# A change to a kernel

A Trainium2 kernel in raw Bass. Each change is traced through the code before it is run; then its result is given, and at the end why.

## The inputs

From the reference program:

~~~python
kernel_name = 'mk_dlrm_tower_d1_rec_r8_1a3c7e'
~~~

The reference program's inputs, by name, type and shape:

~~~text
dense_ctx: float32 [1024, 16]
ids: int32 [1024, 32]
tbl_0: float32 [12500, 64]
tbl_1: float32 [1000, 64]
tbl_2: float32 [1250, 64]
tbl_3: float32 [12500, 64]
tbl_4: float32 [1250, 64]
tbl_5: float32 [1250, 64]
tbl_6: float32 [125000, 64]
tbl_7: float32 [1250, 64]
tbl_8: float32 [1250, 64]
tbl_9: float32 [1250, 64]
tbl_10: float32 [1250, 64]
tbl_11: float32 [1250, 64]
tbl_12: float32 [1250, 64]
tbl_13: float32 [125000, 64]
tbl_14: float32 [12500, 64]
tbl_15: float32 [1250, 64]
tbl_16: float32 [125000, 64]
tbl_17: float32 [1250, 64]
tbl_18: float32 [1250, 64]
tbl_19: float32 [1000, 64]
tbl_20: float32 [12500, 64]
tbl_21: float32 [12500, 64]
tbl_22: float32 [12500, 64]
tbl_23: float32 [1000, 64]
tbl_24: float32 [1250, 64]
tbl_25: float32 [1250, 64]
tbl_26: float32 [12500, 64]
tbl_27: float32 [1000, 64]
tbl_28: float32 [1000, 64]
tbl_29: float32 [1000, 64]
tbl_30: float32 [1250, 64]
tbl_31: float32 [1250, 64]
W_top1: float32 [512, 512]
b_top1: float32 [512]
W_top2: float32 [512, 256]
b_top2: float32 [256]
W_top3: float32 [256, 1]
L0_rec_kernel: float32 [64, 496, 64]
~~~

## The kernel

This version passes the check below.

~~~python
import concourse.bass as bass
from concourse import mybir
from contextlib import ExitStack
BATCH, FIELDS, EMBED, DENSE = 1024, 32, 64, 16
H1, H2 = 512, 256
P = 128
PAIRS = FIELDS * (FIELDS - 1) // 2
TILES = BATCH // P
QUARTERS = TILES // 2
QB = 2 * P
PACKS = FIELDS // 2
GROUP = 4
GROUPS = PACKS // GROUP
GW = 2 * GROUP * EMBED
W = 4 * P
RING = 12
XRING = 2 * PACKS
TRING = 3
ARING = 6
F_UNITS = [(k, j) for k in range(GROUP, PACKS) for j in range(k // GROUP)]
B_UNITS = [(g, part) for g in range(GROUPS) for part in range(2)]
NF, NBU = len(F_UNITS), len(B_UNITS)
BURST = 6
FRING = 2 * BURST
ROUNDS = NF // BURST
LAST = TILES * ROUNDS
CELLS = (
    ([(6, f) for f in range(6)] + [(0, 1)],
     [(7, f) for f in range(7)]),
    ([(2, 0), (2, 1), (2, 3)] + [(4, f) for f in range(4)],
     [(3, 0), (3, 1), (5, 4)] + [(5, f) for f in range(4)]),
)
NCELLS = 7
CW = NCELLS * EMBED
GROUP_SUMS = 2 * 2 * NCELLS
def passes(part, n):
    out = []
    for cell, (field, _) in enumerate(CELLS[part][n]):
        if out and out[-1][0] == field:
            out[-1][2] += 1
        else:
            out.append([field, cell, 1])
    return out
COL, GROUP_COLS, PACK_COLS, _at = {}, [], {}, 0
for _k in range(PACKS):
    if _k % GROUP == 0:
        _begin = _at
        for _part in range(2):
            COL[_k // GROUP, _part] = slice(_at, _at + CW)
            _at += CW
        GROUP_COLS.append(slice(_begin, _at))
    _begin = _at
    for _m in range(_k // GROUP * GROUP):
        COL["F", _k, _m] = slice(_at, _at + P)
        _at += P
    PACK_COLS[_k] = slice(_begin, _at)
KCOLS = _at
def z_slot(u, n):
    at = 2 * u + n
    return at % 3, at // 3
def units_of(t):
    feature = [("F", t, u) for u in range(NF)]
    batch = [("B", t, u) for u in range(NBU)]
    if t < 2:
        out = []
        for x in feature:
            k, j = F_UNITS[x[2]]
            if k % GROUP == 0 and j == 0:
                out += batch[2 * (k // GROUP - 1):2 * (k // GROUP)]
            out.append(x)
        return out + batch[-2:]
    if t < TILES - 1:
        every = NF // NBU
        return [x for n in range(NBU) for x in batch[n:n + 1] + feature[every * n:every * (n + 1)]]
    return [x for n in range(NBU) for x in batch[n:n + 1] + feature[n:n + 1]] + feature[NBU:]
UNITS = [x for t in range(TILES) for x in units_of(t)]
COUNT = {unit: n + 1 for n, unit in enumerate(UNITS)}
TILE_DONE = [max(COUNT["F", t, NF - 1], COUNT["B", t, NBU - 1]) for t in range(TILES)]
ROUND_DONE = [COUNT["F", r // ROUNDS, (r % ROUNDS + 1) * BURST - 1] for r in range(LAST)]
def first_use(p):
    t, k = divmod(p, PACKS)
    g = k // GROUP
    uses = [COUNT["F", t, F_UNITS.index((k, 0))]] if g else []
    return min(uses + [COUNT["B", t, 2 * g]]) - 1
def fills_of(t):
    base, begin = t * PACKS, t * (NF + NBU)
    groups = [tuple(range(base + g, base + g + GROUP)) for g in range(0, PACKS, GROUP)]
    if t == 0:
        return [(groups[0], 0)] + [((p,), first_use(p) - 1) for p in range(base + GROUP, base + PACKS)]
    if t == 1:
        pairs = [(p, p + 1) for p in range(base + GROUP, base + PACKS, 2)]
        return [(groups[0], begin - 2)] + [(pair, first_use(pair[0]) - 2) for pair in pairs]
    if t == 2:
        pairs = [(p, p + 1) for p in range(base + GROUP, base + PACKS, 2)]
        return [(groups[0], begin - 4)] + [(pair, begin + n) for pair, n in zip(pairs, (-1, 1, 5, 9, 15, 22))]
    if t == 3:
        return [(packs, begin + n) for packs, n in zip(groups, (-12, -4, 2, 12))]
    return [(packs, begin + (g - 2) * 8 - 4) for g, packs in enumerate(groups)]
FILLS = [(at, packs) for t in range(TILES) for packs, at in fills_of(t)]
FILL_OF = {p: j for j, (_, packs) in enumerate(FILLS) for p in packs}
TURN_LAG, PIECE_LAG, PIECE_STEP = 16, 24, 8
PIECES = 4
PIECE_BANKS = (2, 2, 2, 1)
PER_QUARTER = sum(PIECE_BANKS)
def schedule():
    at = []
    for n, unit in enumerate(UNITS):
        at.append((n, 2, unit))
    for j, (n, packs) in enumerate(FILLS):
        at.append((n, 1, ("fill", j)))
    for r in range(LAST - 1):
        at.append((min(ROUND_DONE[r] + (3 if r < 2 * ROUNDS else 8), len(UNITS)), 0.5 if r < 2 * ROUNDS else 0.8, ("sums", r)))
    for q in range(QUARTERS):
        done = 2 * (q + 1) * (NF + NBU)
        at.append((min(done + TURN_LAG, len(UNITS)), 0.3, ("turn", q)))
        if q < QUARTERS - 1:
            at += [(done + PIECE_LAG + PIECE_STEP * piece, 0.2, ("piece", q, piece)) for piece in range(PIECES)]
    return [x for _, _, x in sorted(at, key=lambda x: x[:2])]
SCHEDULE = schedule()
def piece_count(q, piece):
    return q * PER_QUARTER + sum(PIECE_BANKS[:piece + 1])
PREP_COUNT = {use: n + 1 for n, use in enumerate(x for x in SCHEDULE if x[0] in ("fill", "turn"))}
TURNS = [x for x in SCHEDULE if x[0] in ("F", "B", "piece")] + [("piece", QUARTERS - 1, piece) for piece in range(PIECES)]
TURN_OF = {who: a for a, who in enumerate(TURNS)}
def scalar_schedule():
    out, halves, units = [], [], 0
    for x in SCHEDULE:
        if x[0] in ("F", "B"):
            units += 1
            if halves and (units % 2 == 0 or x[1] == TILES - 1 and units % 4 == 1):
                out.append(halves.pop(0))
            if x[0] == "B":
                halves += [("half", x[1], x[2], n) for n in range(2)]
        else:
            if x[0] == "turn":
                out += halves
                halves = []
            out.append(x)
    return out
SCALAR_SCHEDULE = scalar_schedule()
def build(nc, ids, tables, kmat, dense, w1, b1, w2, b2, w3, sel, ident, y):
    fp32, i32 = mybir.dt.float32, mybir.dt.int32
    ALU, ACT = mybir.AluOpType, mybir.ActivationFunctionType
    ctx = ExitStack()
    with ctx:
        def sb(name, shape, dt=fp32):
            return ctx.enter_context(nc.sbuf_tensor(name, shape, dt))
        def sem(name):
            return ctx.enter_context(nc.semaphore(name))
        ids_sb = sb("ids_sb", [P, BATCH // P, FIELDS], i32)
        ident_sb = sb("ident_sb", [P, P])
        sel_sb = sb("sel_sb", [P, 62])
        w1_sb = sb("w1_sb", [P, 4, H1])
        w2_sb = sb("w2_sb", [P, H1 // P, H2])
        w3_sb = sb("w3_sb", [P, H2 // P])
        b1_sb = sb("b1_sb", [P, H1 // P])
        b2_sb = sb("b2_sb", [P, H2 // P])
        k_sb = sb("k_sb", [P, KCOLS])
        raw = sb("raw", [P, RING, GW])
        xt = sb("xt", [P, XRING, P])
        prod = sb("prod", [P, FRING, 2, W])
        prod_a = sb("prod_a", [P, ARING, 2, CW])
        zb = sb("zb", [P, TILES, P])
        zt = sb("zt", [P, 3, QB])
        zbt = sb("zbt", [P, QB])
        h1 = sb("h1", [P, H1 // P, QB])
        h2 = sb("h2", [P, H2 // P, QB])
        y_sb = sb("y_sb", [1, 2, QB])
        t_ps = ctx.enter_context(nc.psum_tensor("t_ps", [P, TRING, 2, W], fp32))
        prep_ps = ctx.enter_context(nc.psum_tensor("prep_ps", [P, W], fp32))
        z_ps = ctx.enter_context(nc.psum_tensor("z_ps", [P, W], fp32))
        ids_in, ident_in, sel_in, weights_in = sem("ids_in"), sem("ident_in"), sem("sel_in"), sem("weights_in")
        dense_in = sem("dense_in")
        group_in = [sem(f"group_in{g}") for g in range(GROUPS)]
        k_in = {k: sem(f"k_in{k}") for k in range(GROUP, PACKS)}
        gathered = [sem(f"gathered{s}") for s in range(RING * GROUP)]
        prep_done, prep_copied = sem("prep_done"), sem("prep_copied")
        t_done, prod_done, summed, z_copied = sem("t_done"), sem("prod_done"), sem("summed"), sem("z_copied")
        reduced = sem("reduced")
        layer_done, layer_copied = sem("layer_done"), sem("layer_copied")
        y_stored = [sem(f"y_stored{n}") for n in range(2)]
        block = ctx.enter_context(nc.Block())
        def slot_of(t, k):
            return (t * PACKS + k) % XRING
        def pack_copied(t, k):
            return PREP_COUNT["fill", FILL_OF[t * PACKS + k]]
        def nth(t, u):
            return t * NBU + u
        @block.sync
        def _(sp):
            sp.dma_start(ids_sb[:], ids).then_inc(ids_in, 16)
            sp.dma_start(sel_sb[:], sel).then_inc(sel_in, 16)
            for k in range(PACKS):
                if k == GROUP + 6:
                    sp.wait_ge(prep_done, PREP_COUNT["fill", FILL_OF[0]])
                if k >= 3 * GROUP:
                    sp.wait_ge(prep_done, PREP_COUNT["fill", FILL_OF[k - 2 * GROUP]])
                if k % GROUP == 0:
                    cols = GROUP_COLS[k // GROUP]
                    sp.dma_start(k_sb[:, cols], kmat[:, cols]).then_inc(group_in[k // GROUP], 16)
                if k >= GROUP:
                    cols = PACK_COLS[k]
                    sp.dma_start(k_sb[:, cols], kmat[:, cols]).then_inc(k_in[k], 16)
        @block.gpsimd
        def _(pool):
            pool.wait_ge(ids_in, 16)
            for p in range(TILES * PACKS):
                t, k = divmod(p, PACKS)
                n, at = divmod(p, GROUP)
                if n >= RING and at == 0:
                    pool.wait_ge(prod_done, COUNT["B", (n - RING) // GROUPS, 2 * ((n - RING) % GROUPS) + 1])
                for f in range(2):
                    begin = (2 * at + f) * EMBED
                    nc.gpsimd.indirect_dma_start(
                        raw[:, n % RING, begin:begin + EMBED], None, tables[2 * k + f],
                        bass.IndirectOffsetOnAxis(ap=ids_sb[:, t, 2 * k + f:2 * k + f + 1], axis=0),
                    ).then_inc(gathered[n % RING * GROUP + at], 16)
        @block.scalar
        def _(act):
            act.dma_start(ident_sb[:], ident).then_inc(ident_in, 16)
            act.dma_start(zb[:, :, GROUPS * GROUP_SUMS:P], dense).then_inc(dense_in, 16)
            def load_weights():
                for dst, src in ((w1_sb, w1), (w2_sb, w2), (w3_sb, w3), (b1_sb, b1), (b2_sb, b2)):
                    act.dma_start(dst[:], src).then_inc(weights_in, 16)
            def copy_fill(j):
                act.wait_ge(prep_done, PREP_COUNT["fill", j])
                packs = FILLS[j][1]
                t, n = packs[0] // PACKS, len(packs)
                if t >= 2:
                    act.wait_ge(prod_done, TILE_DONE[t - 2])
                s = packs[0] % XRING
                nc.scalar.activation(xt[:, s:s + n, :], prep_ps[:, 0:n * P], ACT.Copy).then_inc(prep_copied, 1)
            def copy_turned(q):
                act.wait_ge(prep_done, PREP_COUNT["turn", q])
                if q:
                    act.wait_ge(layer_done, piece_count(q - 1, 1))
                nc.scalar.activation(zbt[:], prep_ps[:, 0:QB], ACT.Copy).then_inc(prep_copied, 1)
            def copy_z(t):
                q, half = divmod(t, 2)
                act.wait_ge(summed, (t + 1) * ROUNDS)
                if q:
                    act.wait_ge(layer_done, piece_count(q - 1, 1))
                nc.scalar.activation(zt[:, :, half * P:(half + 1) * P], z_ps[:, 0:3 * P], ACT.Copy).then_inc(z_copied, 1)
            def sum_half(t, u, n):
                g, part = B_UNITS[u]
                own = nth(t, u) % ARING
                act.wait_ge(prod_done, COUNT["B", t, u])
                begin = g * GROUP_SUMS + (2 * part + n) * NCELLS
                for f in range(NCELLS):
                    cells = prod_a[:, own, n, f * EMBED:(f + 1) * EMBED]
                    last = nc.scalar.activation(cells, cells, ACT.Copy, accum_out=zb[:, t, begin + f:begin + f + 1])
                if n:
                    last.then_inc(reduced, 1)
            def copy_layer(q, piece):
                slot = TURN_OF["piece", q, piece] % TRING
                if q == 0 and piece == 0:
                    act.wait_ge(weights_in, 80)
                for n in range(PIECE_BANKS[piece]):
                    act.wait_ge(layer_done, piece_count(q, piece) - PIECE_BANKS[piece] + n + 1)
                    if piece < 2:
                        m = 2 * piece + n
                        nc.scalar.activation(h1[:, m, :], t_ps[:, slot, n, 0:QB], ACT.Relu,
                                             bias=b1_sb[:, m:m + 1]).then_inc(layer_copied, 1)
                    elif piece == 2:
                        nc.scalar.activation(h2[:, n, :], t_ps[:, slot, n, 0:QB], ACT.Relu,
                                             bias=b2_sb[:, n:n + 1]).then_inc(layer_copied, 1)
                    else:
                        if q >= 2:
                            act.wait_ge(y_stored[q % 2], 16 * (q // 2))
                        nc.scalar.activation(y_sb[:, q % 2, :], t_ps[0:1, slot, 0, 0:QB],
                                             ACT.Copy).then_inc(layer_copied, 1)
                if piece == PIECES - 1:
                    act.wait_ge(layer_copied, piece_count(q, piece))
                    act.dma_start(y[:, q * QB:(q + 1) * QB], y_sb[:, q % 2, :]).then_inc(y_stored[q % 2], 16)
            for x in SCALAR_SCHEDULE:
                if x[0] == "fill":
                    copy_fill(x[1])
                elif x[0] == "half":
                    sum_half(*x[1:])
                elif x[0] == "turn":
                    copy_turned(x[1])
                elif x[0] == "piece":
                    copy_layer(*x[1:])
                elif x[0] == "sums" and x[1] % ROUNDS == ROUNDS - 1:
                    copy_z(x[1] // ROUNDS)
                    if x[1] == ROUNDS - 1:
                        load_weights()
            copy_z(TILES - 1)
            for piece in range(PIECES):
                copy_layer(QUARTERS - 1, piece)
            for n in range(2):
                act.wait_ge(y_stored[n], 16 * QUARTERS // 2)
        @block.vector
        def _(dve):
            def feature_multiply(t, u):
                r = t * ROUNDS + u // BURST
                slot, own, here = TURN_OF["F", t, u] % TRING, (t * NF + u) % FRING, slot_of(t, F_UNITS[u][0])
                if r >= 2 and u % BURST == 0:
                    dve.wait_ge(summed, r - 1)
                dve.wait_ge(t_done, COUNT["F", t, u])
                nc.vector.tensor_tensor(prod[:, own].rearrange("p n (m b) -> p (n m) b", b=P),
                                        t_ps[:, slot].rearrange("p n (m b) -> p (n m) b", b=P),
                                        xt[:, here:here + 1, :].broadcast_to([P, 2 * GROUP, P]),
                                        ALU.mult).then_inc(prod_done, 1)
            def batch_multiply(t, u):
                g, part = B_UNITS[u]
                out = prod_a[:, nth(t, u) % ARING]
                product = t_ps[:, TURN_OF["B", t, u] % TRING]
                rows = raw[:, (t * GROUPS + g) % RING, :]
                if nth(t, u) >= ARING:
                    dve.wait_ge(reduced, nth(t, u) - ARING + 1)
                dve.wait_ge(t_done, COUNT["B", t, u])
                def cells_times(cell, cells, fields):
                    cols = slice(cell * EMBED, (cell + cells) * EMBED)
                    return nc.vector.tensor_tensor(
                        out[:, :, cols], product[:, :, cols],
                        rows[:, fields * EMBED:(fields + cells) * EMBED].unsqueeze(1).broadcast_to([P, 2, cells * EMBED]),
                        ALU.mult)
                if part == 0:
                    cells_times(0, 6, 0)
                    cell, other = slice(6 * EMBED, CW), rows[:, EMBED:7 * EMBED].rearrange(
                        "p (c w) -> p c w", w=EMBED)[:, 0:6:5, :]
                else:
                    cells_times(0, 2, 0)
                    cells_times(3, 4, 0)
                    cell, other = slice(2 * EMBED, 3 * EMBED), rows[:, 3 * EMBED:5 * EMBED].rearrange(
                        "p (c w) -> p c w", w=EMBED)
                nc.vector.tensor_tensor(out[:, :, cell], product[:, :, cell], other, ALU.mult).then_inc(prod_done, 1)
            for kind, t, u in UNITS:
                if kind == "F":
                    feature_multiply(t, u)
                else:
                    batch_multiply(t, u)
        @block.tensor
        def _(pe):
            def take_turn(a):
                if a >= TRING:
                    who = TURNS[a - TRING]
                    if who[0] == "piece":
                        pe.wait_ge(layer_copied, piece_count(*who[1:]))
                    else:
                        pe.wait_ge(prod_done, COUNT[who])
                return a % TRING
            def feature_transform(t, u):
                k, j = F_UNITS[u]
                slot = take_turn(TURN_OF["F", t, u])
                pe.wait_ge(prep_copied, pack_copied(t, k))
                if t == 0:
                    pe.wait_ge(k_in[k], 16)
                for i in range(GROUP):
                    cols, x = COL["F", k, GROUP * j + i], slot_of(t, GROUP * j + i)
                    for n in range(2):
                        rows = slice(n * EMBED, (n + 1) * EMBED)
                        last = nc.tensor.matmul(t_ps[:, slot, n, i * P:(i + 1) * P], k_sb[rows, cols], xt[rows, x, :],
                                                start=True, stop=True)
                last.then_inc(t_done, 1)
            def batch_transform(t, u):
                g, part = B_UNITS[u]
                product = t_ps[:, take_turn(TURN_OF["B", t, u])]
                pe.wait_ge(prep_copied, pack_copied(t, GROUP * g + GROUP - 1))
                if t == 0:
                    pe.wait_ge(group_in[g], 16)
                for x in range(2):
                    for n in range(2):
                        todo, rows = passes(part, n), slice(n * EMBED, (n + 1) * EMBED)
                        if x < len(todo):
                            field, cell, cells = todo[x]
                            begin = COL[g, part].start + cell * EMBED
                            last = nc.tensor.matmul(product[:, n, cell * EMBED:(cell + cells) * EMBED],
                                                    xt[rows, slot_of(t, GROUP * g + field // 2), :],
                                                    k_sb[rows, begin:begin + cells * EMBED], start=True, stop=True)
                last.then_inc(t_done, 1)
            def transpose_fill(j):
                if PREP_COUNT["fill", j] > 1:
                    pe.wait_ge(prep_copied, PREP_COUNT["fill", j] - 1)
                for n, p in enumerate(FILLS[j][1]):
                    group, at = divmod(p, GROUP)
                    pe.wait_ge(gathered[group % RING * GROUP + at], 32 * (group // RING + 1))
                    last = nc.tensor.transpose(prep_ps[:, n * P:(n + 1) * P],
                                               raw[:, group % RING, at * P:(at + 1) * P], ident_sb[:])
                last.then_inc(prep_done, 1)
            def turn_sums(q):
                pe.wait_ge(prep_copied, PREP_COUNT["turn", q] - 1)
                pe.wait_ge(reduced, 2 * (q + 1) * NBU)
                if q == 0:
                    pe.wait_ge(dense_in, 16)
                for half in range(2):
                    last = nc.tensor.transpose(prep_ps[:, half * P:(half + 1) * P], zb[:, 2 * q + half, :], ident_sb[:])
                last.then_inc(prep_done, 1)
            def feature_sums(r):
                t, at = divmod(r, ROUNDS)
                pe.wait_ge(prod_done, ROUND_DONE[r])
                if r == 0:
                    pe.wait_ge(sel_in, 16)
                if at == 0 and t:
                    pe.wait_ge(z_copied, t)
                three = [(u, n) for u in range(at * BURST, (at + 1) * BURST) for n in range(2)]
                for x in range(0, len(three), 3):
                    for u, n in three[x:x + 3]:
                        group, pos = z_slot(u, n)
                        weights, src = sel_sb[:, 30 - 2 * pos:62 - 2 * pos], prod[:, (t * NF + u) % FRING, n, :]
                        nc.tensor.matmul(z_ps[32 * group:32 * group + 32, 0:3 * P], weights, src[:, 0:3 * P],
                                         start=(pos == 0), stop=(pos == 15))
                        last = nc.tensor.matmul(z_ps[3 * 32:P, group * P:(group + 1) * P], weights, src[:, 3 * P:W],
                                                start=(pos == 0 and group == 0), stop=(pos == 15 and group == 2))
                last.then_inc(summed, 1)
            def z_part(q, m, part, half=None):
                slot, n = TURN_OF["piece", q, m // 2] % TRING, m % 2
                cols = slice(0, QB) if half is None else slice(half * P, (half + 1) * P)
                z = zt[:, part, cols] if part < 3 else zbt[:, cols]
                return nc.tensor.matmul(t_ps[:, slot, n, cols], w1_sb[:, part, m * P:(m + 1) * P], z,
                                        start=(part == 3), stop=(part == 2 and half != 0))
            def last_layers(q):
                pe.wait_ge(prep_copied, PREP_COUNT["turn", q])
                pe.wait_ge(z_copied, TILES - 1)
                for piece in range(2):
                    take_turn(TURN_OF["piece", q, piece])
                    for m in (2 * piece, 2 * piece + 1):
                        z_part(q, m, 3)
                        for part in range(3):
                            z_part(q, m, part, 0)
                feature_sums(LAST - 1)
                pe.wait_ge(z_copied, TILES)
                for m in range(H1 // P):
                    for part in range(3):
                        last = z_part(q, m, part, 1)
                    last.then_inc(layer_done, 1)
                for piece in range(2, PIECES):
                    layer(q, piece)
            def layer(q, piece):
                slot = take_turn(TURN_OF["piece", q, piece])
                if piece == 0:
                    pe.wait_ge(z_copied, 2 * q + 2)
                    pe.wait_ge(prep_copied, PREP_COUNT["turn", q])
                    if q == 0:
                        pe.wait_ge(weights_in, 80)
                if piece < 2:
                    for m in (2 * piece, 2 * piece + 1):
                        for part in (3, 0, 1, 2):
                            last = z_part(q, m, part)
                        last.then_inc(layer_done, 1)
                elif piece == 2:
                    for n in range(2):
                        for t in range(H1 // P):
                            if n == 0:
                                pe.wait_ge(layer_copied, q * PER_QUARTER + t + 1)
                            last = nc.tensor.matmul(t_ps[:, slot, n, 0:QB], w2_sb[:, t, n * P:(n + 1) * P], h1[:, t, :],
                                                    start=(t == 0), stop=(t == H1 // P - 1))
                        last.then_inc(layer_done, 1)
                else:
                    for t in range(H2 // P):
                        pe.wait_ge(layer_copied, q * PER_QUARTER + H1 // P + t + 1)
                        last = nc.tensor.matmul(t_ps[0:1, slot, 0, 0:QB], w3_sb[:, t:t + 1], h2[:, t, :],
                                                start=(t == 0), stop=(t == H2 // P - 1))
                    last.then_inc(layer_done, 1)
            pe.wait_ge(ident_in, 16)
            for x in SCHEDULE:
                if x[0] == "fill":
                    transpose_fill(x[1])
                elif x[0] == "F":
                    feature_transform(*x[1:])
                elif x[0] == "B":
                    batch_transform(*x[1:])
                elif x[0] == "sums":
                    feature_sums(x[1])
                elif x[0] == "turn":
                    turn_sums(x[1])
                else:
                    layer(*x[1:])
            last_layers(QUARTERS - 1)
def kernel(dense_ctx, ids, W_top1, b_top1, W_top2, b_top2, W_top3, L0_rec_kernel, **tables):
    import numpy as np
    import concourse.bacc as bacc
    from concourse.bass_utils import run_bass_kernel_spmd
    def pair(i, j):
        return i * (2 * FIELDS - 1 - i) // 2 + (j - i - 1)
    k_epf = np.ascontiguousarray(np.asarray(L0_rec_kernel).transpose(2, 1, 0))
    w1 = np.asarray(W_top1)
    kmat = np.zeros((P, KCOLS), k_epf.dtype)
    w1_rows = np.zeros((4, P, H1), w1.dtype)
    sel = np.zeros((P, 62), np.float32)
    sel[:EMBED, 30] = 1
    sel[EMBED:, 31] = 1
    for u, (k, j) in enumerate(F_UNITS):
        for n in range(2):
            group, pos = z_slot(u, n)
            for i in range(GROUP):
                begin = COL["F", k, GROUP * j + i].start
                tile, row = (i, 32 * group + 2 * pos) if i < 3 else (group, 3 * 32 + 2 * pos)
                for c in range(2):
                    p = pair(2 * (GROUP * j + i) + n, 2 * k + c)
                    kmat[n * EMBED:(n + 1) * EMBED, begin + c * EMBED:begin + (c + 1) * EMBED] = k_epf[:, p]
                    w1_rows[tile, row + c] = w1[p]
    for g, part in B_UNITS:
        for n in range(2):
            rows, base = slice(n * EMBED, (n + 1) * EMBED), 2 * GROUP * g
            for cell, (field, other) in enumerate(CELLS[part][n]):
                p = pair(base + min(field, other), base + max(field, other))
                begin = COL[g, part].start + cell * EMBED
                kmat[rows, begin:begin + EMBED] = k_epf[:, p] if field < other else k_epf[:, p].T
                w1_rows[3, g * GROUP_SUMS + (2 * part + n) * NCELLS + cell] = w1[p]
    w1_rows[3, GROUPS * GROUP_SUMS:] = w1[PAIRS:]
    def tiles(a):
        a = np.asarray(a)
        return np.ascontiguousarray(a.reshape(-1, P, a.shape[1]).transpose(1, 0, 2))
    arrays = {
        "ids": tiles(ids),
        "kmat": kmat,
        "dense": tiles(dense_ctx),
        "w1": np.ascontiguousarray(w1_rows.transpose(1, 0, 2)),
        "b1": np.ascontiguousarray(np.asarray(b_top1).reshape(-1, P).T),
        "w2": tiles(W_top2),
        "b2": np.ascontiguousarray(np.asarray(b_top2).reshape(-1, P).T),
        "w3": np.ascontiguousarray(np.asarray(W_top3).reshape(-1, P).T),
        "sel": sel,
        "ident": np.eye(P, dtype=np.float32),
    }
    for f in range(FIELDS):
        arrays[f"tbl_{f}"] = np.ascontiguousarray(tables[f"tbl_{f}"])
    nc = bacc.Bacc("TRN2", target_bir_lowering=False, num_devices=1)
    aps = {n: nc.dram_tensor(n, a.shape, mybir.dt.from_np(a.dtype), kind="ExternalInput").ap()
           for n, a in arrays.items()}
    y = nc.dram_tensor("y", (1, BATCH), mybir.dt.float32, kind="ExternalOutput").ap()
    build(nc, tables=[aps.pop(f"tbl_{f}") for f in range(FIELDS)], y=y, **aps)
    r = run_bass_kernel_spmd(nc, [arrays], core_ids=[0])
    return r.results[0]["y"].reshape(BATCH, 1)
~~~

## The check

Each version is built for the chip and then run in the instruction-level simulator with its race detector on. The run must end, and the outputs must be finite and agree with the reference within bounds. A version can fail by a data race, a semaphore race, a deadlock, NaN or inf, wrong values, a read of memory that it has not written, or a refusal by the build. The simulator fills memory that was never written with NaN and refuses most reads of bytes that still belong to an earlier tile. The race detector takes semaphore waits and drains, with what follows from them, as order. Queue order serves between TensorE's matmuls and transposes, except in the row-tile case below; on another engine it does not order a compute instruction's write after an earlier compute instruction's read, whatever the distance. It also counts as data races, when nothing orders them, two engines on one PSUM bank and 32-partition quadrant, reads included; two matmuls from different row tiles of one tiling mode into one bank and quadrant; and two Pool instructions in which different Q7 cores both read or both write the same 16 partitions, the cores being counted from each operand's start partition. A wait on an engine's compute instruction covers its earlier compute instructions. Most reads of SBUF or PSUM bytes last written under another tensor's name are refused, padding included.

## Change 1, to the kernel above

~~~diff
--- before.py
+++ after.py
@@ -16,14 +16,18 @@
 RING = 12
 XRING = 2 * PACKS
 TRING = 3
-ARING = 6
-F_UNITS = [(k, j) for k in range(GROUP, PACKS) for j in range(k // GROUP)]
+ARING = 7
+_UNITS = [(k, j) for k in range(GROUP, PACKS) for j in range(k // GROUP)]
+CROSS_UNITS = _UNITS[1::3]
+F_UNITS = [x for n, x in enumerate(_UNITS) if n % 3 != 1]
 B_UNITS = [(g, part) for g in range(GROUPS) for part in range(2)]
-NF, NBU = len(F_UNITS), len(B_UNITS)
-BURST = 6
+NF, NC, NBU = len(F_UNITS), len(CROSS_UNITS), len(B_UNITS)
+NU = NF + NC + NBU
+BURST = 4
 FRING = 2 * BURST
 ROUNDS = NF // BURST
 LAST = TILES * ROUNDS
+ZBLOCKS = 2
 CELLS = (
     ([(6, f) for f in range(6)] + [(0, 1)],
      [(7, f) for f in range(7)]),
@@ -50,40 +54,54 @@
             _at += CW
         GROUP_COLS.append(slice(_begin, _at))
     _begin = _at
-    for _m in range(_k // GROUP * GROUP):
-        COL["F", _k, _m] = slice(_at, _at + P)
-        _at += P
+    for _j in range(_k // GROUP):
+        if (_k, _j) in CROSS_UNITS:
+            COL["C", _k, _j] = slice(_at, _at + W)
+            _at += W
+        else:
+            for _m in range(GROUP * _j, GROUP * (_j + 1)):
+                COL["F", _k, _m] = slice(_at, _at + P)
+                _at += P
     PACK_COLS[_k] = slice(_begin, _at)
 KCOLS = _at
-def z_slot(u, n):
-    at = 2 * u + n
-    return at % 3, at // 3
+def z_slot(u, n, half):
+    at = (2 * u + n) * 2 + half
+    return at % 4, at // 4
 def units_of(t):
     feature = [("F", t, u) for u in range(NF)]
+    cross = [("C", t, u) for u in range(NC)]
     batch = [("B", t, u) for u in range(NBU)]
     if t < 2:
-        out = []
-        for x in feature:
-            k, j = F_UNITS[x[2]]
-            if k % GROUP == 0 and j == 0:
-                out += batch[2 * (k // GROUP - 1):2 * (k // GROUP)]
-            out.append(x)
-        return out + batch[-2:]
+        return sorted(batch + cross + feature, key=last_pack)
+    mixed = [x for n in range(NC) for x in (cross[n], feature[2 * n], batch[n], feature[2 * n + 1])]
     if t < TILES - 1:
-        every = NF // NBU
-        return [x for n in range(NBU) for x in batch[n:n + 1] + feature[every * n:every * (n + 1)]]
-    return [x for n in range(NBU) for x in batch[n:n + 1] + feature[n:n + 1]] + feature[NBU:]
+        return mixed
+    return [x for n in range(NC) for x in (cross[n], batch[n], feature[n])] + feature[NC:]
+def last_pack(unit):
+    kind, t, u = unit
+    if kind == "B":
+        return GROUP * B_UNITS[u][0] + GROUP - 1
+    return F_UNITS[u][0] if kind == "F" else CROSS_UNITS[u][0]
 UNITS = [x for t in range(TILES) for x in units_of(t)]
 COUNT = {unit: n + 1 for n, unit in enumerate(UNITS)}
-TILE_DONE = [max(COUNT["F", t, NF - 1], COUNT["B", t, NBU - 1]) for t in range(TILES)]
+TILE_DONE = [NU * (t + 1) for t in range(TILES)]
 ROUND_DONE = [COUNT["F", r // ROUNDS, (r % ROUNDS + 1) * BURST - 1] for r in range(LAST)]
 def first_use(p):
     t, k = divmod(p, PACKS)
-    g = k // GROUP
-    uses = [COUNT["F", t, F_UNITS.index((k, 0))]] if g else []
-    return min(uses + [COUNT["B", t, 2 * g]]) - 1
+    return min(COUNT[unit] for unit in units_of(t) if last_pack(unit) >= k) - 1 if t < 2 else None
+def group_free(t, g):
+    return max([COUNT["B", t, 2 * g + 1]] + [COUNT["C", t, u] for u, (_, j) in enumerate(CROSS_UNITS) if j == g])
+def vector_sums(unit):
+    kind, t, u = unit
+    if kind == "B":
+        return ()
+    return (0, 1) if u % VSTEP == 0 else (1,)
+VSTEP = 4
+SIDE = [x for x in UNITS if x[0] != "F"]
+NTH = {unit: n for n, unit in enumerate(SIDE)}
+VECTOR_COUNT = {x: n + 1 for n, x in enumerate((*unit, n) for unit in SIDE for n in vector_sums(unit))}
 def fills_of(t):
-    base, begin = t * PACKS, t * (NF + NBU)
+    base, begin = t * PACKS, t * NU
     groups = [tuple(range(base + g, base + g + GROUP)) for g in range(0, PACKS, GROUP)]
     if t == 0:
         return [(groups[0], 0)] + [((p,), first_use(p) - 1) for p in range(base + GROUP, base + PACKS)]
@@ -99,6 +117,7 @@
 FILLS = [(at, packs) for t in range(TILES) for packs, at in fills_of(t)]
 FILL_OF = {p: j for j, (_, packs) in enumerate(FILLS) for p in packs}
 TURN_LAG, PIECE_LAG, PIECE_STEP = 16, 24, 8
+SUMS_LAG = 5
 PIECES = 4
 PIECE_BANKS = (2, 2, 2, 1)
 PER_QUARTER = sum(PIECE_BANKS)
@@ -109,9 +128,9 @@
     for j, (n, packs) in enumerate(FILLS):
         at.append((n, 1, ("fill", j)))
     for r in range(LAST - 1):
-        at.append((min(ROUND_DONE[r] + (3 if r < 2 * ROUNDS else 8), len(UNITS)), 0.5 if r < 2 * ROUNDS else 0.8, ("sums", r)))
+        at.append((min(ROUND_DONE[r] + (3 if r < 2 * ROUNDS else SUMS_LAG), len(UNITS)), 0.5 if r < 2 * ROUNDS else 0.8, ("sums", r)))
     for q in range(QUARTERS):
-        done = 2 * (q + 1) * (NF + NBU)
+        done = 2 * (q + 1) * NU
         at.append((min(done + TURN_LAG, len(UNITS)), 0.3, ("turn", q)))
         if q < QUARTERS - 1:
             at += [(done + PIECE_LAG + PIECE_STEP * piece, 0.2, ("piece", q, piece)) for piece in range(PIECES)]
@@ -120,24 +139,33 @@
 def piece_count(q, piece):
     return q * PER_QUARTER + sum(PIECE_BANKS[:piece + 1])
 PREP_COUNT = {use: n + 1 for n, use in enumerate(x for x in SCHEDULE if x[0] in ("fill", "turn"))}
-TURNS = [x for x in SCHEDULE if x[0] in ("F", "B", "piece")] + [("piece", QUARTERS - 1, piece) for piece in range(PIECES)]
+TURNS = [x for x in SCHEDULE if x[0] in ("F", "C", "B", "piece")] + [("piece", QUARTERS - 1, piece) for piece in range(PIECES)]
 TURN_OF = {who: a for a, who in enumerate(TURNS)}
 def scalar_schedule():
-    out, halves, units = [], [], 0
+    out, banks, units = [], [], 0
     for x in SCHEDULE:
-        if x[0] in ("F", "B"):
+        if x[0] in ("F", "C", "B"):
             units += 1
-            if halves and (units % 2 == 0 or x[1] == TILES - 1 and units % 4 == 1):
-                out.append(halves.pop(0))
-            if x[0] == "B":
-                halves += [("half", x[1], x[2], n) for n in range(2)]
+            if banks and units % 8 in HALF_AT:
+                out.append(banks.pop(0))
+            if x[0] != "F":
+                banks += [("sum", *x, n) for n in range(2) if n not in vector_sums(x)]
         else:
             if x[0] == "turn":
-                out += halves
-                halves = []
+                out += banks
+                banks = []
             out.append(x)
     return out
+HALF_AT = (0, 1, 2, 4, 5, 6)
 SCALAR_SCHEDULE = scalar_schedule()
+SCALAR_COUNT = {x[1:]: n + 1 for n, x in enumerate(x for x in SCALAR_SCHEDULE if x[0] == "sum")}
+def tile_sums(t, counts):
+    return max(n for x, n in counts.items() if x[1] <= t)
+def side_cells(unit):
+    kind, _, u = unit
+    if kind == "C":
+        return 2 * GROUP, P + u * 4 * GROUP
+    return NCELLS, B_UNITS[u][0] * GROUP_SUMS + 2 * B_UNITS[u][1] * NCELLS
 def build(nc, ids, tables, kmat, dense, w1, b1, w2, b2, w3, sel, ident, y):
     fp32, i32 = mybir.dt.float32, mybir.dt.int32
     ALU, ACT = mybir.AluOpType, mybir.ActivationFunctionType
@@ -159,10 +187,10 @@
         raw = sb("raw", [P, RING, GW])
         xt = sb("xt", [P, XRING, P])
         prod = sb("prod", [P, FRING, 2, W])
-        prod_a = sb("prod_a", [P, ARING, 2, CW])
-        zb = sb("zb", [P, TILES, P])
-        zt = sb("zt", [P, 3, QB])
-        zbt = sb("zbt", [P, QB])
+        prod_a = sb("prod_a", [P, ARING, 2, W])
+        zb = sb("zb", [P, TILES, 2 * P])
+        zt = sb("zt", [P, ZBLOCKS, QB])
+        zbt = sb("zbt", [P, 2, QB])
         h1 = sb("h1", [P, H1 // P, QB])
         h2 = sb("h2", [P, H2 // P, QB])
         y_sb = sb("y_sb", [1, 2, QB])
@@ -176,7 +204,7 @@
         gathered = [sem(f"gathered{s}") for s in range(RING * GROUP)]
         prep_done, prep_copied = sem("prep_done"), sem("prep_copied")
         t_done, prod_done, summed, z_copied = sem("t_done"), sem("prod_done"), sem("summed"), sem("z_copied")
-        reduced = sem("reduced")
+        scalar_summed, vector_summed = sem("scalar_summed"), sem("vector_summed")
         layer_done, layer_copied = sem("layer_done"), sem("layer_copied")
         y_stored = [sem(f"y_stored{n}") for n in range(2)]
         block = ctx.enter_context(nc.Block())
@@ -184,8 +212,6 @@
             return (t * PACKS + k) % XRING
         def pack_copied(t, k):
             return PREP_COUNT["fill", FILL_OF[t * PACKS + k]]
-        def nth(t, u):
-            return t * NBU + u
         @block.sync
         def _(sp):
             sp.dma_start(ids_sb[:], ids).then_inc(ids_in, 16)
@@ -208,7 +234,7 @@
                 t, k = divmod(p, PACKS)
                 n, at = divmod(p, GROUP)
                 if n >= RING and at == 0:
-                    pool.wait_ge(prod_done, COUNT["B", (n - RING) // GROUPS, 2 * ((n - RING) % GROUPS) + 1])
+                    pool.wait_ge(prod_done, group_free(*divmod(n - RING, GROUPS)))
                 for f in range(2):
                     begin = (2 * at + f) * EMBED
                     nc.gpsimd.indirect_dma_start(
@@ -234,23 +260,22 @@
                 act.wait_ge(prep_done, PREP_COUNT["turn", q])
                 if q:
                     act.wait_ge(layer_done, piece_count(q - 1, 1))
-                nc.scalar.activation(zbt[:], prep_ps[:, 0:QB], ACT.Copy).then_inc(prep_copied, 1)
+                nc.scalar.activation(zbt[:].rearrange("p n b -> p (n b)"), prep_ps[:], ACT.Copy).then_inc(prep_copied, 1)
             def copy_z(t):
                 q, half = divmod(t, 2)
                 act.wait_ge(summed, (t + 1) * ROUNDS)
                 if q:
                     act.wait_ge(layer_done, piece_count(q - 1, 1))
-                nc.scalar.activation(zt[:, :, half * P:(half + 1) * P], z_ps[:, 0:3 * P], ACT.Copy).then_inc(z_copied, 1)
-            def sum_half(t, u, n):
-                g, part = B_UNITS[u]
-                own = nth(t, u) % ARING
-                act.wait_ge(prod_done, COUNT["B", t, u])
-                begin = g * GROUP_SUMS + (2 * part + n) * NCELLS
-                for f in range(NCELLS):
-                    cells = prod_a[:, own, n, f * EMBED:(f + 1) * EMBED]
-                    last = nc.scalar.activation(cells, cells, ACT.Copy, accum_out=zb[:, t, begin + f:begin + f + 1])
-                if n:
-                    last.then_inc(reduced, 1)
+                nc.scalar.activation(zt[:, :, half * P:(half + 1) * P], z_ps[:, 0:ZBLOCKS * P], ACT.Copy).then_inc(z_copied, 1)
+            def sum_bank(*who):
+                unit, n = who[:3], who[3]
+                cells, begin = side_cells(unit)
+                act.wait_ge(prod_done, COUNT[unit])
+                for f in range(cells):
+                    product = prod_a[:, NTH[unit] % ARING, n, f * EMBED:(f + 1) * EMBED]
+                    at = begin + n * cells + f
+                    last = nc.scalar.activation(product, product, ACT.Copy, accum_out=zb[:, unit[1], at:at + 1])
+                last.then_inc(scalar_summed, 1)
             def copy_layer(q, piece):
                 slot = TURN_OF["piece", q, piece] % TRING
                 if q == 0 and piece == 0:
@@ -275,8 +300,8 @@
             for x in SCALAR_SCHEDULE:
                 if x[0] == "fill":
                     copy_fill(x[1])
-                elif x[0] == "half":
-                    sum_half(*x[1:])
+                elif x[0] == "sum":
+                    sum_bank(*x[1:])
                 elif x[0] == "turn":
                     copy_turned(x[1])
                 elif x[0] == "piece":
@@ -302,14 +327,31 @@
                                         t_ps[:, slot].rearrange("p n (m b) -> p (n m) b", b=P),
                                         xt[:, here:here + 1, :].broadcast_to([P, 2 * GROUP, P]),
                                         ALU.mult).then_inc(prod_done, 1)
+            def side_slot(unit):
+                n = NTH[unit]
+                if n >= ARING:
+                    there = [SCALAR_COUNT[(*SIDE[n - ARING], bank)] for bank in range(2)
+                             if bank not in vector_sums(SIDE[n - ARING])]
+                    if there:
+                        dve.wait_ge(scalar_summed, max(there))
+                dve.wait_ge(t_done, COUNT[unit])
+                return prod_a[:, n % ARING], t_ps[:, TURN_OF[unit] % TRING]
+            def cross_multiply(t, u):
+                out, product = side_slot(("C", t, u))
+                rows = raw[:, (t * GROUPS + CROSS_UNITS[u][1]) % RING, :]
+                nc.vector.tensor_tensor(out, product, rows.unsqueeze(1).broadcast_to([P, 2, W]),
+                                        ALU.mult).then_inc(prod_done, 1)
+            def vector_sum(unit, n):
+                cells, begin = side_cells(unit)
+                dve.wait_ge(prod_done, COUNT[unit])
+                nc.vector.tensor_reduce(zb[:, unit[1], begin + n * cells:begin + (n + 1) * cells],
+                                        prod_a[:, NTH[unit] % ARING, n, 0:cells * EMBED].rearrange(
+                                            "p (c w) -> p c w", w=EMBED),
+                                        mybir.AxisListType.X, ALU.add).then_inc(vector_summed, 1)
             def batch_multiply(t, u):
                 g, part = B_UNITS[u]
-                out = prod_a[:, nth(t, u) % ARING]
-                product = t_ps[:, TURN_OF["B", t, u] % TRING]
+                out, product = side_slot(("B", t, u))
                 rows = raw[:, (t * GROUPS + g) % RING, :]
-                if nth(t, u) >= ARING:
-                    dve.wait_ge(reduced, nth(t, u) - ARING + 1)
-                dve.wait_ge(t_done, COUNT["B", t, u])
                 def cells_times(cell, cells, fields):
                     cols = slice(cell * EMBED, (cell + cells) * EMBED)
                     return nc.vector.tensor_tensor(
@@ -326,11 +368,18 @@
                     cell, other = slice(2 * EMBED, 3 * EMBED), rows[:, 3 * EMBED:5 * EMBED].rearrange(
                         "p (c w) -> p c w", w=EMBED)
                 nc.vector.tensor_tensor(out[:, :, cell], product[:, :, cell], other, ALU.mult).then_inc(prod_done, 1)
-            for kind, t, u in UNITS:
+            due = []
+            for unit in UNITS:
+                kind, t, u = unit
                 if kind == "F":
                     feature_multiply(t, u)
+                elif kind == "C":
+                    cross_multiply(t, u)
                 else:
                     batch_multiply(t, u)
+                for who in due:
+                    vector_sum(*who)
+                due = [(unit, n) for n in vector_sums(unit)] if kind != "F" else []
         @block.tensor
         def _(pe):
             def take_turn(a):
@@ -370,6 +419,17 @@
                                                     xt[rows, slot_of(t, GROUP * g + field // 2), :],
                                                     k_sb[rows, begin:begin + cells * EMBED], start=True, stop=True)
                 last.then_inc(t_done, 1)
+            def cross_transform(t, u):
+                k, j = CROSS_UNITS[u]
+                product = t_ps[:, take_turn(TURN_OF["C", t, u])]
+                pe.wait_ge(prep_copied, pack_copied(t, k))
+                if t == 0:
+                    pe.wait_ge(k_in[k], 16)
+                for n in range(2):
+                    rows = slice(n * EMBED, (n + 1) * EMBED)
+                    last = nc.tensor.matmul(product[:, n, :], xt[rows, slot_of(t, k), :], k_sb[rows, COL["C", k, j]],
+                                            start=True, stop=True)
+                last.then_inc(t_done, 1)
             def transpose_fill(j):
                 if PREP_COUNT["fill", j] > 1:
                     pe.wait_ge(prep_copied, PREP_COUNT["fill", j] - 1)
@@ -381,11 +441,15 @@
                 last.then_inc(prep_done, 1)
             def turn_sums(q):
                 pe.wait_ge(prep_copied, PREP_COUNT["turn", q] - 1)
-                pe.wait_ge(reduced, 2 * (q + 1) * NBU)
+                pe.wait_ge(scalar_summed, tile_sums(2 * q + 1, SCALAR_COUNT))
+                pe.wait_ge(vector_summed, tile_sums(2 * q + 1, VECTOR_COUNT))
                 if q == 0:
                     pe.wait_ge(dense_in, 16)
-                for half in range(2):
-                    last = nc.tensor.transpose(prep_ps[:, half * P:(half + 1) * P], zb[:, 2 * q + half, :], ident_sb[:])
+                for part in range(2):
+                    for half in range(2):
+                        begin = part * QB + half * P
+                        last = nc.tensor.transpose(prep_ps[:, begin:begin + P],
+                                                   zb[:, 2 * q + half, part * P:(part + 1) * P], ident_sb[:])
                 last.then_inc(prep_done, 1)
             def feature_sums(r):
                 t, at = divmod(r, ROUNDS)
@@ -394,35 +458,35 @@
                     pe.wait_ge(sel_in, 16)
                 if at == 0 and t:
                     pe.wait_ge(z_copied, t)
-                three = [(u, n) for u in range(at * BURST, (at + 1) * BURST) for n in range(2)]
-                for x in range(0, len(three), 3):
-                    for u, n in three[x:x + 3]:
-                        group, pos = z_slot(u, n)
-                        weights, src = sel_sb[:, 30 - 2 * pos:62 - 2 * pos], prod[:, (t * NF + u) % FRING, n, :]
-                        nc.tensor.matmul(z_ps[32 * group:32 * group + 32, 0:3 * P], weights, src[:, 0:3 * P],
-                                         start=(pos == 0), stop=(pos == 15))
-                        last = nc.tensor.matmul(z_ps[3 * 32:P, group * P:(group + 1) * P], weights, src[:, 3 * P:W],
-                                                start=(pos == 0 and group == 0), stop=(pos == 15 and group == 2))
+                for u in range(at * BURST, (at + 1) * BURST):
+                    for n in range(2):
+                        for half in range(2):
+                            group, pos = z_slot(u, n, half)
+                            last = nc.tensor.matmul(z_ps[32 * group:32 * group + 32, 0:ZBLOCKS * P],
+                                                    sel_sb[:, 30 - 2 * pos:62 - 2 * pos],
+                                                    prod[:, (t * NF + u) % FRING, n, half * QB:(half + 1) * QB],
+                                                    start=(pos == 0), stop=(pos == 15))
                 last.then_inc(summed, 1)
             def z_part(q, m, part, half=None):
                 slot, n = TURN_OF["piece", q, m // 2] % TRING, m % 2
                 cols = slice(0, QB) if half is None else slice(half * P, (half + 1) * P)
-                z = zt[:, part, cols] if part < 3 else zbt[:, cols]
+                z = zt[:, part, cols] if part < ZBLOCKS else zbt[:, part - ZBLOCKS, cols]
                 return nc.tensor.matmul(t_ps[:, slot, n, cols], w1_sb[:, part, m * P:(m + 1) * P], z,
-                                        start=(part == 3), stop=(part == 2 and half != 0))
+                                        start=(part == ZBLOCKS), stop=(part == ZBLOCKS - 1 and half != 0))
             def last_layers(q):
                 pe.wait_ge(prep_copied, PREP_COUNT["turn", q])
                 pe.wait_ge(z_copied, TILES - 1)
                 for piece in range(2):
                     take_turn(TURN_OF["piece", q, piece])
                     for m in (2 * piece, 2 * piece + 1):
-                        z_part(q, m, 3)
-                        for part in range(3):
+                        for part in range(ZBLOCKS, 4):
+                            z_part(q, m, part)
+                        for part in range(ZBLOCKS):
                             z_part(q, m, part, 0)
                 feature_sums(LAST - 1)
                 pe.wait_ge(z_copied, TILES)
                 for m in range(H1 // P):
-                    for part in range(3):
+                    for part in range(ZBLOCKS):
                         last = z_part(q, m, part, 1)
                     last.then_inc(layer_done, 1)
                 for piece in range(2, PIECES):
@@ -436,7 +500,7 @@
                         pe.wait_ge(weights_in, 80)
                 if piece < 2:
                     for m in (2 * piece, 2 * piece + 1):
-                        for part in (3, 0, 1, 2):
+                        for part in (2, 3, 0, 1):
                             last = z_part(q, m, part)
                         last.then_inc(layer_done, 1)
                 elif piece == 2:
@@ -459,6 +523,8 @@
                     transpose_fill(x[1])
                 elif x[0] == "F":
                     feature_transform(*x[1:])
+                elif x[0] == "C":
+                    cross_transform(*x[1:])
                 elif x[0] == "B":
                     batch_transform(*x[1:])
                 elif x[0] == "sums":
@@ -483,14 +549,20 @@
     sel[EMBED:, 31] = 1
     for u, (k, j) in enumerate(F_UNITS):
         for n in range(2):
-            group, pos = z_slot(u, n)
             for i in range(GROUP):
+                group, pos = z_slot(u, n, i // 2)
                 begin = COL["F", k, GROUP * j + i].start
-                tile, row = (i, 32 * group + 2 * pos) if i < 3 else (group, 3 * 32 + 2 * pos)
+                tile, row = i % 2, 32 * group + 2 * pos
                 for c in range(2):
                     p = pair(2 * (GROUP * j + i) + n, 2 * k + c)
                     kmat[n * EMBED:(n + 1) * EMBED, begin + c * EMBED:begin + (c + 1) * EMBED] = k_epf[:, p]
                     w1_rows[tile, row + c] = w1[p]
+    for u, (k, j) in enumerate(CROSS_UNITS):
+        for n in range(2):
+            for m in range(2 * GROUP):
+                p, begin = pair(2 * GROUP * j + m, 2 * k + n), COL["C", k, j].start + m * EMBED
+                kmat[n * EMBED:(n + 1) * EMBED, begin:begin + EMBED] = k_epf[:, p].T
+                w1_rows[3, u * 4 * GROUP + n * 2 * GROUP + m] = w1[p]
     for g, part in B_UNITS:
         for n in range(2):
             rows, base = slice(n * EMBED, (n + 1) * EMBED), 2 * GROUP * g
@@ -498,8 +570,8 @@
                 p = pair(base + min(field, other), base + max(field, other))
                 begin = COL[g, part].start + cell * EMBED
                 kmat[rows, begin:begin + EMBED] = k_epf[:, p] if field < other else k_epf[:, p].T
-                w1_rows[3, g * GROUP_SUMS + (2 * part + n) * NCELLS + cell] = w1[p]
-    w1_rows[3, GROUPS * GROUP_SUMS:] = w1[PAIRS:]
+                w1_rows[2, g * GROUP_SUMS + (2 * part + n) * NCELLS + cell] = w1[p]
+    w1_rows[2, GROUPS * GROUP_SUMS:] = w1[PAIRS:]
     def tiles(a):
         a = np.asarray(a)
         return np.ascontiguousarray(a.reshape(-1, P, a.shape[1]).transpose(1, 0, 2))
~~~

### Trace

1. The diff, in order:
   - Constants: ARING 7, BURST 4, FRING 8, new CROSS_UNITS, NC, NU, ZBLOCKS.
   - COL gains "C" entries of width W; `z_slot` takes a half.
   - `units_of` gets a new order, with `last_pack`; TILE_DONE, `first_use` and `group_free` follow.
   - `vector_sums`, SIDE, NTH and VECTOR_COUNT are new.
   - `fills_of`: only `begin = t * NU` changes. SUMS_LAG is 5.
   - The scalar schedule pops banks; SCALAR_COUNT, `tile_sums` and `side_cells` are new.
   - Buffers: prod_a, zb, zt, zbt. Semaphore `reduced` is split into `scalar_summed` and `vector_summed`.
   - Pool wait, `copy_turned`, `copy_z`, `sum_bank`.
   - DVE: `side_slot`, `cross_multiply`, `vector_sum`, and a `due` list.
   - PE: `cross_transform`, `turn_sums`, `feature_sums`, `z_part`, layers.
   - Host: kmat and w1 rows.

2. Counts. `_UNITS` has 4·1+4·2+4·3 = 24 entries: indices 0-3 are (4,0),(5,0),(6,0),(7,0), then 4 (8,0), 5 (8,1), 6 (9,0), 7 (9,1), 8 (10,0), and so on. `_UNITS[1::3]` takes 1, 4, 7, 10, 13, 16, 19, 22, so CROSS_UNITS = (5,0),(8,0),(9,1),(11,0),(12,1),(13,1),(14,1),(15,1). NC = 8, NF = 16, NBU = 8, NU = 32. ROUNDS = 4. KCOLS is unchanged, since W equals four times P.

3. Space. prod falls from 48 to 32 KiB; prod_a grows 7 KiB, zb 4 KiB, zbt 1 KiB; zt falls 1 KiB. The total shrinks. PSUM stays at 6+1+1 banks.

4. zb coverage. Do all 256 columns get written before the transpose? B sums fill 0..111, dense fills 112..127, C sums start at `P + u * 4 * GROUP`, that is 128+16u, 16 wide, ending at 255 for u = 7. `turn_sums` waits on both sum counts and `dense_in`. Complete.

5. z_ps. `z_slot` runs over 64 values: group 0..3, pos 0..15. Each group is its own 32-partition quadrant, and `start=(pos == 0)` clears only bank × quadrant, as the Trainium skill's PSUM page states. The tiles are K = 128, so no row tiles differ. The host rows use the same `z_slot(u, n, i // 2)` and `tile = i % 2`, matching columns half·256 + (i%2)·128. Consistent.

6. prod_a reuse on DVE. Can `cross_multiply` overwrite a slot that `vector_sum` still reads, seven side units later? `side_slot` waits only on `scalar_summed` and `t_done`. But the PE issues that unit after `pe.wait_ge(prod_done, COUNT[who])` for the turn three earlier, or, where that turn is a piece, for the turn before it. The sum of side unit n is issued right after the next unit's multiply; seven side units on, the unit three or four turns back lies after it. A wait on that later `prod_done` covers the earlier reduce, and `t_done` carries it back. Ordered. The scalar bank is covered by `max(there)`.

7. raw. `cross_multiply` reads group j, and `group_free` includes both the last B and every C of that j, so the pool's overwrite waits for those multiplies. The gather before the read is ordered through the transposes, `prep_copied` and `t_done`. Sound.

8. Cross matmuls. Rows 0:64 go to bank n = 0, rows 64:128 to bank n = 1 of the slot, so different row tiles have different banks. kmat transposed rows agree with stationary xt of pack k. N = 512 is one bank. Legal.

9. PE order against the fills, tiles 0 and 1. `sorted(..., key=last_pack)` makes units wait for packs in ascending order; `first_use` takes the first unit with `last_pack(unit) >= k`, and fills lie one or two positions before. The first pair of tile 1, packs 4 and 5, precedes its user F(4,0). Holds.

10. Tile 2. Its fill line is outside the changed lines: pairs go at `begin + n` with `(-1, 1, 5, 9, 15, 22)`, begin = 64. So packs (4,5) are at 63, (6,7) at 65, (8,9) at 69, (10,11) at 73, (12,13) at 79, (14,15) at 86. These constants were set for the earlier order of batch then three features, where position 6 was the first to use pack 8.

11. The new order `(cross[n], feature[2 * n], batch[n], feature[2 * n + 1])` gives, from 64: C(5,0), F(4,0), B0, F(6,0), then at 68 C1 = (8,0), at 69 F(7,0), B1, F(8,1), C(9,1) at 72. The question is whether pack 8 is transposed before position 68. The sort key of C1 is (68, 2); the key of fill (8,9) is (69, 1). The fill comes after C1 in SCHEDULE.

12. Follow it on PE. `cross_transform(2, 1)` has k = 8 and runs `pe.wait_ge(prep_copied, pack_copied(t, k))`. That value is PREP_COUNT of fill (8,9). `copy_fill` on ScalarE first waits for `prep_done` at that same count, which only `transpose_fill` increments, later in the same PE stream. No other increment can raise `prep_copied` that far, because each copy waits for its own count in `prep_done`. PE waits on itself through ScalarE for ever.

13. Could another path satisfy it? `prep_copied` rises one per fill or turn copy. Any turn item placed earlier is counted in PREP_COUNT by SCHEDULE order, so it does not substitute for the missing fill. The same shape recurs: C3 = (11,0) at 76 follows fill 73, which is fine; C4 = (12,1) at 80 follows 79, fine. One inversion is enough.

14. Weighing. The accesses of tiles 0 and 1 are ordered by the waits followed in steps 6 to 9, and no race or bad value was found ahead of tile 2. The inversion is fixed in the instruction streams, so it is met on every schedule. The forecast is a hang in tile 2, with PE at C(8,0) waiting for a pack that it has yet to transpose.

Verdict before the run: it deadlocks (chance of passing: 3 in 100).

### Result

The version deadlocked.

~~~text
DeadlockException: Deadlock detected!
simulate(): machine quiescent with 16 timeline(s) still parked — deadlock:
  Core 0: PE waits for ACT, ACT waits for PE.
  Core 0: PE is stuck at I-4234 (Matmult, kernel.py:430): prep_copied (Sem170) is 23 and must be >= 24. ACT I-1310 (Activation, kernel.py:258) would add 1, but comes 1 instruction after I-1309, where ACT is stuck; 27 more instructions would add to it.
  Core 0: ACT is stuck at I-1309 (EventSemaphore, just before kernel.py:258): prep_done (Sem169) is 23 and must be >= 24. PE I-4240 (Matmult, kernel.py:439) would add 1, but comes 4 instructions after I-4234, where PE is stuck; 27 more instructions would add to it.
  Core 0: PL is stuck at I-568 (RegisterMove, just before kernel.py:240): prod_done (Sem172) is 68 and must be >= 77. DVE I-2793 (TensorTensor, kernel.py:342) would add 1, but DVE is stuck at it; 187 more instructions would add to it.
  Core 0: SP is stuck at I-6436 (EventSemaphore, just after kernel.py:229): barrier_Pool_Activation_PE_DVE_SP_
~~~

## Trying a fix

Steps 10 to 12 found this fault. PE at I-4234 is the cross unit of pack 8; it needs `prep_copied` 24, the count of tile 2's fill (8,9), and ACT needs `prep_done` 24 from PE's later I-4240. That fill must precede position 68.

~~~diff
--- before.py
+++ after.py
@@ -111,5 +111,5 @@
     if t == 2:
         pairs = [(p, p + 1) for p in range(base + GROUP, base + PACKS, 2)]
-        return [(groups[0], begin - 4)] + [(pair, begin + n) for pair, n in zip(pairs, (-1, 1, 5, 9, 15, 22))]
+        return [(groups[0], begin - 4)] + [(pair, begin + n) for pair, n in zip(pairs, (-1, 1, 3, 9, 15, 22))]
     if t == 3:
         return [(packs, begin + n) for packs, n in zip(groups, (-12, -4, 2, 12))]
~~~

Fill (8,9) now sits at 67, ahead of its first user at 68. The other pairs of tile 2 are first used at 64, 67, 75, 80 and 88, with fills at 63, 65, 73, 79 and 86; tiles 3 to 7 also fill ahead. Counts follow SCHEDULE, so they move along, and no space changes. What remains is a fault in the later tiles, the turns or the last layers that the hang hid; the scalar backlog stays short there. Chance of passing: 88 in 100.

The patched version passed the check.

The pass confirms that the one fill was the fault, and it shows no second fault in the later tiles, turns or last layers; the patched version was not run on a chip. The patch cures it and adds no wait: fill (8,9) moves from 69 to 67, two positions earlier, and comes before its first consumer. The new unit order stays whole. Another place to mend was the `mixed` order, by putting a unit of an earlier pack ahead of C(8,0).

## Why change 1 failed

A producer and its consumer that share one engine's in-order stream, here PE's, must stand there in that order when the consumer waits on a count that cannot be reached without the producer. The rule comes from the code's waits. Before the change, tile 2 first used pack 8 at its position 6, after the fill at offset 5. A chip would hang too, since both waits are semaphore waits that nothing else meets; it was not run there.

The trace in hindsight. The forecast was right, and steps 10 to 12 decided it. The counts of the message settle step 13's doubt: no turn copy stood in for the missing fill. A recount finds this the only inversion in tile 2, and the patched version bears that out by passing with that single offset changed. One clause of step 12 is too narrow: `prep_done` is incremented not only by `transpose_fill` but also by `turn_sums`, whose first turn, at 80, also lies behind C(8,0), so the conclusion holds. The trace named no second fault, and the run showed none.

To carry over. When the order of work units changes, recompute every hand-set offset that places a producer in the same queue, and compare it with the new position of its first consumer, tile by tile.
